# A change to a kernel

A Trainium2 kernel in raw Bass. Each change is traced through the code before it is run; then its result is given, and at the end why.

## The inputs

From the reference program:

~~~python
kernel_name = 'mk_adaln_attn_ffn_d1_seqx_r8_0429c1'
~~~

The reference program's inputs, by name, type and shape:

~~~text
x: float32 [8, 128, 256]
cond_2048: float32 [8, 256]
L0_cond_rms_weight: float32 [256]
L0_cond_Wk: float32 [256, 256]
L0_cond_Wo: float32 [256, 256]
L0_cond_ln_gamma: float32 [256]
L0_cond_ln_beta: float32 [256]
L0_attn_Wq: float32 [256, 2048]
L0_attn_Wk: float32 [256, 2048]
L0_attn_Wv: float32 [256, 2048]
L0_attn_Wo: float32 [2048, 256]
L0_attn_lambda_init: float32 [16]
L0_cond2_W_ih: float32 [256, 768]
L0_cond2_W_hh: float32 [256, 768]
L0_cond2_b_ih: float32 [768]
L0_cond2_b_hh: float32 [768]
L0_ffn_gate_W_packed: int32 [2048, 128]
L0_ffn_gate_scales: float32 [2048, 8]
L0_ffn_up_W_packed: int32 [2048, 128]
L0_ffn_up_scales: float32 [2048, 8]
L0_ffn_down_W_packed: int32 [256, 1024]
L0_ffn_down_scales: float32 [256, 64]
~~~

## The kernel

This version passes the check below. Parts that the changes do not touch are left out, as marked.

~~~python
from contextlib import ExitStack
import numpy as np
import concourse.bass as bass
from concourse import mybir
F32 = mybir.dt.float32
BF16 = mybir.dt.bfloat16
F32R = mybir.dt.float32r
I32 = mybir.dt.int32
ALU = mybir.AluOpType
ACT = mybir.ActivationFunctionType
AX = mybir.AxisListType.X
P = 128
B, T, D = 8, 128, 256
KT = D // P
NBLK = 8
BLK = T // NBLK
H = 16
HD = 128
HHD = HD // 2
SCALE = 1.0 / float(np.sqrt(HHD))
GB = 4
NG = B // GB
UNITS = NG * H
PAIRS = UNITS // 2
W4 = GB * T
MLP = 2048
MT = MLP // P
QB = 32
PK = 3 * P
NQ = 2 * PK // QB
GATES = 3 * D
STEPS = 16
CHUNKS = T // STEPS
QD = 32
NQD = P // QD
FQ = D // NQD
TOK = STEPS * B
NJ = 4
MJ = MT // NJ
BLOCKS = [("last", MJ - 1), ("gate", 0), ("up", 0), ("turn", 0), ("gate", 1), ("in", 0), ("up", 1), ("down", 0),
          ("in", 1), ("gate", 2), ("up", 2), ("down", 1), ("gate", 3), ("up", 3), ("down", 2)]
PIECES = {("in", 0): 2 * KT, ("in", 1): KT, ("turn", 0): 1}
def plan_slots():
    pieces = [(kind, j, i) for kind, j in BLOCKS for i in range(PIECES.get((kind, j), NJ))]
    slots, ends = [[] for _ in range(STEPS)], {}
    for at, (kind, j, i) in enumerate(pieces):
        slot = at * STEPS // len(pieces)
        slots[slot].append((kind, j, i))
        ends[kind, j] = slot
    return slots, ends
SLOTS, ENDS = plan_slots()
SQUARE_AT = [ENDS["gate", j] + 1 for j in range(MJ)]
TANH_AT = [max(SQUARE_AT[j] + 1, ENDS["up", j] + 1) for j in range(MJ)]
GATES_AT = [ENDS["in", i] + 1 for i in range(2)]
FINISH_AT = ENDS["last", MJ - 1] + 1
ROWS_AT = ENDS["turn", 0]
HALF = STEPS // 2
EPS_RMS = 1e-6
EPS_LN = 1e-6
MASKED = -1e30
GELU_A = 0.044715
GELU_C = 0.7978845608028654
def build(nc, x, cond, rms_weight, Wk_c, Wo_c, ln_gamma, ln_beta, Wq, Wk, Wv, Wo, lambda_init,
          W_ih, W_hh, b_ih, b_hh, gate_W, gate_s, up_W, up_s, down_W, down_s, out):
    ctx = ExitStack()
    with ctx:
        def sb(name, shape, dt=F32):
            return ctx.enter_context(nc.sbuf_tensor(name, shape, dt))
        def sem(name):
            return ctx.enter_context(nc.semaphore(name))
        bank = [ctx.enter_context(nc.psum_tensor(f"bank{i}", [P, 512], F32)) for i in range(8)]
# ... lines 72 to 103 left out
        row_p = sb("row_p", [1, B, NBLK])
        weighted = sb("weighted", [P, KT, B * NBLK])
        attendedT = sb("attendedT", [P, KT, B])
        proj = sb("proj", [B, D])
        stats = sb("stats", [P, B, 6])
        meanvar = sb("meanvar", [P, B, 2])
        var_e = sb("var_e", [P, B])
        std = sb("std", [P, B])
        rstd = sb("rstd", [P, B])
        xT = sb("xT", [P, KT, B, T])
        hT = sb("hT", [P, KT, B * T])
        lam = sb("lam", [P, H])
        lam_e = sb("lam_e", [P, H])
        lam_1 = sb("lam_1", [P, H])
        lam_r = sb("lam_r", [P, H])
        neg_lam = sb("neg_lam", [P, H])
        wqkv = [sb(f"wqkv{i}", [P, 3, KT, HD]) for i in range(2)]
        wo = [sb(f"wo{i}", [P, D]) for i in range(2)]
        w_hi = sb("w_hi", [P, 2, KT, HD], F32R)
        w_lo = sb("w_lo", [P, 2, KT, HD], F32R)
        h_hi, h_lo = (nc.alloc_sbuf_tensor_at(name, [P, NG, KT, W4], F32R, offset=x_at + i * 4 * B * D)
                      for i, name in enumerate(("h_hi", "h_lo")))
        qT = sb("qT", [P, W4])
        kT = sb("kT", [P, W4])
        v = [sb(f"v{i}", [P, GB, HD]) for i in range(2)]
        neg_max = sb("neg_max", [P, 2, GB])
        exps = sb("exps", [P, 2, GB, T])
        sums = sb("sums", [P, 2, GB])
        rsums = sb("rsums", [P, 2, GB])
        coef2 = sb("coef2", [P, GB])
        probs1 = sb("probs1", [P, GB, T])
        diff = sb("diff", [P, GB, T])
        diffT = sb("diffT", [P, W4])
        attT = sb("attT", [P, W4])
        x2T = sb("x2T", [P, KT, T, B])
        packed = sb("packed", [P, 3, P], I32)
        scales = sb("scales", [P, NQ])
        code = sb("code", [P, PK, 2], I32)
        sign = sb("sign", [P, PK, 2], I32)
        line2 = sb("line2", [P, PK, 2])
        line3 = sb("line3", [P, PK, 2])
        mag = sb("mag", [P, PK, 2])
        value = sb("value", [P, PK, 2])
        wscaled = sb("wscaled", [P, NQ, QB])
        wguT = sb("wguT", [P, 2 * KT, MLP])
        wdT = sb("wdT", [P, MT, D])
        wih = sb("wih", [P, KT, GATES])
        whh = sb("whh", [P, KT, GATES])
        gate_bias = sb("gate_bias", [P, GATES])
        bias_h = sb("bias_h", [P, 2 * D])
        x_chunk = sb("x_chunk", [P, KT, TOK])
        gates_next = sb("gates_next", [P, NQD, 3 * FQ])
        gates = x_xn.rearrange("p a b d -> p (a b d)").rearrange("p (t f) -> p t f", t=STEPS)
        bias_hn = sb("bias_hn", [P, FQ])
# ... lines 158 to 173 left out
        wc_in, row_in, gru_in = sem("wc_in"), sem("row_in"), sem("gru_in")
        consts = sem("consts")
        pool_zero = sem("pool_zero")
        wcT_mm, wcT_ev_v, wcT_ev_a = sem("wcT_mm"), sem("wcT_ev_v"), sem("wcT_ev_a")
        blocks_mm, blocks_ev = sem("blocks_mm"), sem("blocks_ev")
        dot_done, h_ready = sem("dot_done"), sem("h_ready")
        xT_mm, xT_ev = sem("xT_mm"), sem("xT_ev")
        keys_mm, ssq_done, rms_done = sem("keys_mm"), sem("ssq_done"), sem("rms_done")
        ms_done, score_done, score_mm = sem("ms_done"), sem("score_done"), sem("score_mm")
        rows_done, rexp_done, probs_done = sem("rows_done"), sem("rexp_done"), sem("probs_done")
        bcast_mm, att_done, proj_mm, proj_ev = sem("bcast_mm"), sem("att_done"), sem("proj_mm"), sem("proj_ev")
        projb_mm, var_done, std_done, xn_done = sem("projb_mm"), sem("var_done"), sem("std_done"), sem("xn_done")
        hT_mm, hT_ev = sem("hT_mm"), sem("hT_ev")
        lam_exp, lam_done = sem("lam_exp"), sem("lam_done")
        dve1 = sem("dve1")
        wqkv_in = [sem(f"wqkv_in{i}") for i in range(2)]
        wo_in = [sem(f"wo_in{i}") for i in range(2)]
        packed_in, bias_in = sem("packed_in"), sem("bias_in")
        q_mm, k_mm, v_mm, s_mm = sem("q_mm"), sem("k_mm"), sem("v_mm"), sem("s_mm")
        t_mm, wo_mm, o_mm = sem("t_mm"), sem("wo_mm"), sem("o_mm")
        w_hi_done, w_lo_done, h_hi_done, h_lo_done = sem("w_hi_done"), sem("w_lo_done"), sem("h_hi_done"), sem("h_lo_done")
        q_ev, k_ev, v_ev, t_ev, o_ev = sem("q_ev"), sem("k_ev"), sem("v_ev"), sem("t_ev"), sem("o_ev")
        max_done, exp_done = sem("max_done"), sem("exp_done")
        rsum_done, coef_done, diff_done = sem("rsum_done"), sem("coef_done"), sem("diff_done")
        bits_done, lines_done, mag_done = sem("bits_done"), sem("lines_done"), sem("mag_done")
        value_done, wscaled_done, deq_mm, deq_ev = sem("value_done"), sem("wscaled_done"), sem("deq_mm"), sem("deq_ev")
        y_ev = sem("y_ev")
        step_mm, rz_act, n_act = sem("step_mm"), sem("rz_act"), sem("n_act")
        rhn_done, npre_done, zc_done, zn_done = sem("rhn_done"), sem("npre_done"), sem("zc_done"), sem("zn_done")
        hrow_done, h_zero, ab_in = sem("hrow_done"), sem("h_zero"), sem("ab_in")
        preset_rz, preset_n = sem("preset_rz"), sem("preset_n")
        half_in = [sem(f"half_in{i}") for i in range(2)]
        gates_set = sem("gates_set")
        x_chunk_done, gates_mm, gates_ev = sem("x_chunk_done"), sem("gates_mm"), sem("gates_ev")
        hchunk_done = sem("hchunk_done")
        gate_mm, up_mm, down_mm = sem("gate_mm"), sem("up_mm"), sem("down_mm")
        sq_done, arg_done, tanh_done = sem("sq_done"), sem("arg_done"), sem("tanh_done")
        lin_done, inter_done, fin_done = sem("lin_done"), sem("inter_done"), sem("fin_done")
        tr_mm, tr_ev, stored = sem("tr_mm"), sem("tr_ev"), sem("stored")
        def cols(b, n, k):
            return bank[b][:, 0:n * k].rearrange("p (n k) -> p n k", n=n)
        QB_, KB_, VB_, SB_, TO_, YB_ = 0, 1, 2, (3, 4), 5, (6, 7)
        RZ_, N_, GATE_, UP_, DOWN_, TR_ = 0, 1, (2, 3), (4, 5), 6, 7
        n_rows = 3
        block = ctx.enter_context(nc.Block())
        def attention(eng, step):
            for g in range(NG):
                first, last = g * H // 2, (g + 1) * H // 2 - 1
                for p in (first,):
                    for par in range(2):
                        step(p, 2 * p + par, par, g)
                with eng.Fori(first + 1, last) as p:
                    for par in range(2):
                        step(p, p * 2 + par, par, g)
                for par in range(2):
                    step(last, 2 * last + par, par, g)
        def chunks(eng, chunk):
            chunk(0, True, False, True, False)
            chunk(1, True, True, True, False)
            with eng.Fori(2, CHUNKS - 1) as c:
                chunk(c, True, True, True, True)
            chunk(CHUNKS - 1, True, True, False, True)
            chunk(CHUNKS, False, True, False, True)
        @block.sync
        def _(sp):
            x_src = x.rearrange("b t d -> t b d")
            for i in range(2):
                sp.dma_start(x_sb[:, i * GB:(i + 1) * GB, :], x_src[:, i * GB:(i + 1) * GB, :]).then_inc(x_in[i], 16)
            def load_wqkv(u, par, h):
                if not (isinstance(u, int) and u < 2):
                    sp.wait_ge(v_mm, u - 1)
                for i, w in enumerate((Wq, Wk, Wv)):
                    src = w.rearrange("(k p) n -> p k n", p=P)
                    sp.dma_start(wqkv[par][:, i, :, :], src[:, :, bass.ds(h * HD, HD)]).then_inc(wqkv_in[par], 16)
            def load_wo(u, par, h):
                if not (isinstance(u, int) and u < 2):
                    sp.wait_ge(wo_mm, u - 1)
                sp.dma_start(wo[par][:, :], Wo[bass.ds(h * HD, HD), :]).then_inc(wo_in[par], 16)
            def load_packed(p):
                if not (isinstance(p, int) and p < 1):
                    sp.wait_ge(wscaled_done, p)
                sp.dma_start(packed[:, 0, :], gate_W[bass.ds(p * P, P), :]).then_inc(packed_in, 16)
                sp.dma_start(packed[:, 1, :], up_W[bass.ds(p * P, P), :]).then_inc(packed_in, 16)
                sp.dma_start(packed[:, 2, :].rearrange("p (k m) -> p k m", k=KT),
                             down_W.rearrange("(k p) m -> p k m", p=P)[:, :, bass.ds(p * (P // 2), P // 2)]).then_inc(packed_in, 16)
                sp.dma_start(scales[:, 0:8], gate_s[bass.ds(p * P, P), :]).then_inc(packed_in, 16)
                sp.dma_start(scales[:, 8:16], up_s[bass.ds(p * P, P), :]).then_inc(packed_in, 16)
                sp.dma_start(scales[:, 16:24].rearrange("p (k m) -> p k m", k=KT),
                             down_s.rearrange("(k p) m -> p k m", p=P)[:, :, bass.ds(p * 4, 4)]).then_inc(packed_in, 16)
            load_wqkv(0, 0, 0)
            load_wqkv(1, 1, 1)
            load_packed(0)
            sp.dma_start(wih[:, :, :], W_ih.rearrange("(k p) n -> p k n", p=P)).then_inc(gru_in, 16)
            b_ih_row, b_hh_row = (b.rearrange("(a n) -> a n", a=1) for b in (b_ih, b_hh))
            sp.dma_start(gate_bias[:, :], b_ih_row.broadcast_to([P, GATES])).then_inc(gru_in, 16)
            sp.dma_start(bias_h[:, :], b_hh_row[:, 0:2 * D].broadcast_to([P, 2 * D])).then_inc(gru_in, 16)
            for j in range(NQD):
                n0 = 2 * D + j * FQ
                sp.dma_start(bias_hn[j * QD:(j + 1) * QD, :],
                             b_hh_row[:, n0:n0 + FQ].broadcast_to([QD, FQ])).then_inc(bias_in, 16)
            sp.wait_ge(h_zero, 1)
            for j in range(NQD):
                sp.dma_start(whh[j * QD:(j + 1) * QD, :, :],
                             W_hh[j * FQ:(j + 1) * FQ, :].rearrange("(k i) n -> i k n", i=QD)).then_inc(gru_in, 16)
                sp.dma_start(h_row[j * QD:j * QD + B, :], cond[:, j * FQ:(j + 1) * FQ]).then_inc(gru_in, 16)
            def step(p, u, par, g):
                h = u - g * H
                if isinstance(u, int) and h >= H - 2:
                    if g < NG - 1:
                        load_wqkv(u + 2, par, h + 2 - H)
                else:
                    load_wqkv(u + 2, par, h + 2)
                load_wo(u, par, h)
                if par == 1 and not (isinstance(p, int) and p == PAIRS - 1):
                    load_packed(p + 1)
            attention(sp, step)
            def load_gates(c, half):
                if isinstance(c, int) and c == 0:
                    sp.wait_ge(gates_set, 1)
                elif half == 0:
                    sp.wait_ge(preset_n, c * STEPS - HALF)
                else:
                    sp.wait_ge(preset_n, c * STEPS)
                sp.wait_ge(gates_ev, 2 * c + 2)
                rows = slice(half * HALF * B, (half + 1) * HALF * B)
                for j in range(NQD):
                    sp.dma_start(gates[j * QD:j * QD + B, half * HALF:(half + 1) * HALF, 0:3 * FQ],
                                 gates_next[rows, j, :]).then_inc(half_in[half], 16)
            load_gates(0, 0)
            load_gates(0, 1)
            def store(c, gru, mlp, more, end):
                if end:
                    store_chunk(c - 2)
                if more:
                    load_gates(c + 1, 0)
                    load_gates(c + 1, 1)
            def store_chunk(f):
                sp.wait_ge(tr_ev, f + 1)
                sp.dma_start(out[:, bass.ds(f * STEPS, STEPS), :], out_sb[:, :]).then_inc(stored, 16)
            chunks(sp, store)
            store_chunk(CHUNKS - 1)
            sp.wait_ge(stored, 16 * CHUNKS)
        @block.gpsimd
        def _(pool):
            pool.memset(ident[:, :], 0.0).then_inc(pool_zero, 1)
            pool.memset(mask[:, :, :], 0.0).then_inc(pool_zero, 1)
            pool.memset(block_of[:, :], 1.0).then_inc(pool_zero, 1)
            pool.memset(batch_of[:, :, :], 0.0).then_inc(pool_zero, 1)
            pool.memset(h_row[:, :], 0.0).then_inc(h_zero, 1)
            pool.memset(ones_row[:, :], 1.0).then_inc(consts, 1)
            pool.wait_ge(pool_zero, 4)
            pool.affine_select(out=ident[:, :], in_=ident[:, :], compare_op=ALU.not_equal, fill=1.0, base=0,
                               pattern=[[-1, P]], channel_multiplier=1).then_inc(pool_zero, 1)
            pool.affine_select(out=mask[:, :, :], in_=mask[:, :, :], compare_op=ALU.is_ge, fill=MASKED, base=0,
                               pattern=[[0, GB], [-1, T]], channel_multiplier=1).then_inc(consts, 1)
            pool.affine_select(out=block_of[:, :], in_=block_of[:, :], compare_op=ALU.is_ge, fill=0.0, base=0,
                               pattern=[[-BLK, NBLK]], channel_multiplier=1).then_inc(pool_zero, 1)
            pool.affine_select(out=batch_of[:, :, :], in_=batch_of[:, :, :], compare_op=ALU.not_equal, fill=1.0,
                               base=0, pattern=[[-1, B], [0, P]], channel_multiplier=1).then_inc(consts, 1)
            pool.wait_ge(pool_zero, 6)
            pool.tensor_copy(ident_h[:, :], ident[:, :]).then_inc(consts, 1)
            pool.affine_select(out=block_of[:, :], in_=block_of[:, :], compare_op=ALU.is_ge, fill=0.0,
                               base=BLK - 1, pattern=[[BLK, NBLK]], channel_multiplier=-1).then_inc(consts, 1)
            def split_weights(u, par):
                pool.wait_ge(w_hi_done, u + 1)
                pool.tensor_tensor(w_lo[:, :, :, :], wqkv[par][:, 0:2, :, :], w_hi[:, :, :, :].bitcast(F32),
                                   ALU.subtract).then_inc(w_lo_done, 1)
            def step(p, u, par, g):
                if not (isinstance(u, int) and u == UNITS - 1):
                    split_weights(u + 1, 1 - par)
            split_weights(0, 0)
            attention(pool, step)
            pool.wait_ge(k_mm, UNITS)
            pool.wait_ge(bias_in, 16 * NQD)
            pool.memset(gates[:, :, 0:3 * FQ], 0.0)
            pool.tensor_copy(gates[:, :, 3 * FQ:4 * FQ],
                             bias_hn[:, :].unsqueeze(1).broadcast_to([P, STEPS, FQ])).then_inc(gates_set, 1)
        NCONST = 5
        NGRU = 3 + 2 * NQD
        @block.tensor
        def _(pe):
            pe.wait_ge(consts, NCONST)
            pe.wait_ge(wc_in, 32)
            for i, (w, b) in enumerate(((wk_c, 0), (wo_c, 1))):
                dst = cols(b, KT, D)
                for c in range(KT):
                    for r in range(KT):
                        last = pe.transpose(dst[:, c, r * P:(r + 1) * P], w[:, r, c * P:(c + 1) * P], ident[:, :])
                last.then_inc(wcT_mm, 1)
            blk = bank[2][:, 0:KT * B * NBLK].rearrange("p (k b n) -> p k b n", k=KT, b=B)
            for b in range(B):
                if b % GB == 0:
                    pe.wait_ge(x_in[b // GB], 16)
                for k in range(KT):
                    last = pe.matmul(blk[:, k, b, :], x_sb[:, b, k * P:(k + 1) * P], block_of[:, :],
                                     start=True, stop=True)
            last.then_inc(blocks_mm, 1)
            pe.wait_ge(blocks_ev, 1)
# ... lines 372 to 385 left out
            pe.matmul(bank[0][:, 0:B * NBLK], ones_row[:, :], row_p.rearrange("a b n -> a (b n)"),
                      start=True, stop=True).then_inc(bcast_mm, 1)
            pe.wait_ge(att_done, 1)
            pe.wait_ge(wcT_ev_a, 1)
# ... lines 390 to 395 left out
            for b in range(B):
                last = pe.matmul(cols(4 + b // 2, 2, D)[:, b % 2, :], batch_of[:, b, :], proj[:, :],
                                 start=True, stop=True)
                if b % 2:
                    last.then_inc(projb_mm, 1)
# ... lines 401 to 409 left out
            def keep_warm(b, n):
                for _ in range(n):
                    pe.matmul(bank[b][:, :], ident_h[:, :], mask.rearrange("p b s -> p (b s)"), start=True, stop=True)
            def project(p, u, par, g):
                w = wqkv[par]
                pe.wait_ge(w_lo_done, u + 1)
                for i, (b, done) in enumerate(((QB_, q_mm), (KB_, k_mm))):
                    for k in range(KT):
                        for n, (w_part, h_part) in enumerate(((w_hi, h_hi), (w_hi, h_lo), (w_lo, h_hi))):
                            last = pe.matmul(bank[b][:, :], w_part[:, i, k, :], h_part[:, g, k, :],
                                             start=(k == 0 and n == 0), stop=(k == KT - 1 and n == 2))
                    last.then_inc(done, 1)
                pe.wait_ge(wqkv_in[par], p * 48 + 48)
                if not (isinstance(u, int) and u == 0):
                    pe.wait_ge(v_ev, u)
                if not (isinstance(u, int) and u <= 2):
                    pe.wait_ge(deq_ev, 2 * (p - 1 + par) - 1)
                for b in range(GB):
                    for k in range(KT):
                        t0 = (g * GB + b) * T
                        last = pe.matmul(bank[VB_][:, b * HD:(b + 1) * HD], hT[:, k, t0:t0 + T], w[:, 2, k, :],
                                         start=(k == 0), stop=(k == KT - 1))
                last.then_inc(v_mm, 1)
            def turn_weights(p):
                pe.wait_ge(wscaled_done, p + 1)
                src = wscaled.rearrange("p n q -> p (n q)")
                for n in range(2):
                    last = pe.transpose(bank[VB_][:, n * P:(n + 1) * P], src[:, (4 + n) * P:(5 + n) * P], ident[:, :])
                last.then_inc(deq_mm, 1)
                for n in range(4):
                    last = pe.transpose(bank[TO_][:, n * P:(n + 1) * P], src[:, n * P:(n + 1) * P], ident[:, :])
                last.then_inc(deq_mm, 1)
            def project_out(u, par, f, start, stop):
                if f == 0:
                    pe.wait_ge(wo_in[par], (u - par) * 8 + 16)
                    pe.wait_ge(o_ev, u + 1)
                last = pe.matmul(bank[YB_[f]][:, :], wo[par][:, f * P:(f + 1) * P], attT[:, :],
                                 start=start, stop=stop, skip_group_check=True)
                if f == KT - 1:
                    last.then_inc(wo_mm, 1)
            def step(p, u, par, g):
                at = u - g * H if isinstance(u, int) else -1
                pe.wait_ge(q_ev, u + 1)
                pe.wait_ge(k_ev, u + 1)
                if not (isinstance(u, int) and u == 0):
                    pe.wait_ge(exp_done, 2 * u)
                for i in range(2):
                    pe.matmul(bank[SB_[i]][:, :], ident_h[:, :], mask.rearrange("p b s -> p (b s)"),
                              start=True, stop=False, skip_group_check=True)
                for b in range(GB):
                    for i in range(2):
                        rows = slice(i * HHD, (i + 1) * HHD)
                        last = pe.matmul(bank[SB_[i]][:, b * T:(b + 1) * T], qT[rows, b * T:(b + 1) * T],
                                         kT[rows, b * T:(b + 1) * T], start=False, stop=(b == GB - 1),
                                         skip_group_check=True)
                last.then_inc(s_mm, 1)
                if par == 0 and not (isinstance(p, int) and p == 0):
                    pe.wait_ge(v_ev, u + 1)
                    pe.wait_ge(o_ev, u)
                    turn_weights(p - 1)
                if not (isinstance(u, int) and u == UNITS - 1):
                    project(p + par, u + 1, 1 - par, g + (at == H - 1))
                else:
                    keep_warm(QB_, 24)
                out_of = not (isinstance(u, int) and u == 0)
                if out_of:
                    if at == 1 and g > 0:
                        pe.wait_ge(y_ev, g)
                    project_out(u - 1, 1 - par, 0, start=(at == 1), stop=(at == 0))
                if not (isinstance(p, int) and p == 0):
                    pe.wait_ge(deq_ev, 2 * p)
                for b in range(GB):
                    if b % 2 == 0:
                        pe.wait_ge(diff_done, 2 * u + (b // 2 + 1))
                    last = pe.transpose(bank[TO_][:, b * T:(b + 1) * T], diff[:, b, :], ident[:, :])
                last.then_inc(t_mm, 1)
                if out_of:
                    project_out(u - 1, 1 - par, 1, start=(at == 1), stop=(at == 0))
                pe.wait_ge(t_ev, u + 1)
                pe.wait_ge(v_ev, u + 1)
                for b in range(GB):
                    last = pe.matmul(bank[TO_][:, b * T:(b + 1) * T], v[par][:, b, :], diffT[:, b * T:(b + 1) * T],
                                     start=True, stop=True)
                last.then_inc(o_mm, 1)
            project(0, 0, 0, 0)
            attention(pe, step)
            for f in range(KT):
                project_out(UNITS - 1, 1, f, start=False, stop=True)
            turn_weights(PAIRS - 1)
            pe.wait_ge(gru_in, 16 * NGRU)
            pe.wait_ge(y_ev, NG)
            pe.wait_ge(deq_ev, 2 * PAIRS)
            def gates_in(c, part, i):
                g, k = i // KT, i % KT
                if i == 0:
                    pe.wait_ge(x_chunk_done, c + 1)
                    if part == 1:
                        pe.wait_ge(gates_ev, 2 * c + 1)
                    elif not (isinstance(c, int) and c <= 2):
                        pe.wait_ge(tr_ev, c - 2)
                n0 = (2 * part + g) * D
                last = pe.matmul(bank[TR_][:, g * D:(g + 1) * D], x_chunk[:, k, :], wih[:, k, n0:n0 + D],
                                 start=(k == 0), stop=(k == KT - 1))
                if i == PIECES["in", part] - 1:
                    last.then_inc(gates_mm, 1)
            def recur(t, s):
                for b, at, first, n, preset in ((RZ_, 0, 0, 2, preset_rz), (N_, FQ, 2, 1, preset_n)):
                    pe.wait_ge(preset, t + 1)
                    for k in range(KT):
                        for j in range(NQD):
                            last = pe.matmul(bank[b][j * QD:(j + 1) * QD, at:at + n * FQ],
                                             ring[:, (s - 1) % STEPS, k, :],
                                             whh[:, k, :].rearrange("p (g f) -> p g f", g=3)[:, first:first + n,
                                                                                             j * FQ:(j + 1) * FQ],
                                             start=False, stop=(k == KT - 1), skip_group_check=True,
                                             tile_position=(0, j * QD))
                    last.then_inc(step_mm, 1)
            def hidden(f, j, n, up):
                if n == 0 and j == 0 and not up:
                    pe.wait_ge(hchunk_done, f + 1)
                if n == 0 and not up and not (isinstance(f, int) and f == 0 and j < 2):
                    pe.wait_ge(inter_done, f * MJ + max(j - 1, 0))
                dst = bank[(UP_ if up else GATE_)[j % 2]]
                m = NJ * j + n
                for k in range(KT):
                    last = pe.matmul(dst[:, n * TOK:(n + 1) * TOK], wguT[:, (KT if up else 0) + k, m * P:(m + 1) * P],
                                     hchunk[:, k, :], start=(k == 0), stop=(k == KT - 1))
                if n == NJ - 1:
                    last.then_inc(up_mm if up else gate_mm, 1)
            def down(f, j, n):
                if n == 0:
                    pe.wait_ge(inter_done, f * MJ + (j + 1))
                    if j == 0 and not (isinstance(f, int) and f == 0):
                        pe.wait_ge(fin_done, f)
                m = NJ * j + n
                for o in range(KT):
                    last = pe.matmul(bank[DOWN_][:, o * TOK:(o + 1) * TOK], wdT[:, m, o * P:(o + 1) * P],
                                     inter[j % 2][:, n * TOK:(n + 1) * TOK], start=(m == 0 and o == 0),
                                     stop=(m == MT - 1), skip_group_check=True)
                if n == NJ - 1:
                    last.then_inc(down_mm, 1)
            def turn_out(f):
                pe.wait_ge(fin_done, f + 1)
                if not (isinstance(f, int) and f >= CHUNKS - 2):
                    pe.wait_ge(gates_ev, 2 * f + 6)
                else:
                    pe.wait_ge(tr_ev, f)
                for o in range(KT):
                    last = pe.transpose(bank[TR_][:, o * P:(o + 1) * P],
                                        fin[:, o, :, :].rearrange("p b t -> p (b t)"), ident[:, :])
                last.then_inc(tr_mm, 1)
# ... lines 561 to 590 left out
        def _(act):
# ... lines 592 to 601 left out
            act.wait_ge(wcT_mm, 2)
            act.activation(woT_c[:, :, :], cols(1, KT, D), ACT.Copy).then_inc(wcT_ev_a, 1)
            act.wait_ge(dot_done, 1)
            act.activation(junk64a[:, :], bank[3][0:B * NBLK, 0:D], ACT.Square, accum_out=ssq[:, :]).then_inc(ssq_done, 1)
            act.wait_ge(xT_mm, 1)
            xT_flat = xT.rearrange("p k b t -> p (k b t)")
            for n in range(2):
                act.activation(xT_flat[:, n * 512:(n + 1) * 512], bank[4 + n][:, :], ACT.Copy).then_inc(xT_ev, 1)
            act.wait_ge(ms_done, 1)
            act.activation(rms[:, :], ms[:, :], ACT.Sqrt).then_inc(rms_done, 1)
            for n in range(2, 4):
                act.activation(xT_flat[:, n * 512:(n + 1) * 512], bank[4 + n][:, :], ACT.Copy).then_inc(xT_ev, 1)
            act.wait_ge(rows_done, 1)
            act.activation(row_e[:, :, :], row_s[:, :, :], ACT.Exp).then_inc(rexp_done, 1)
# ... lines 616 to 618 left out
            for g in range(NG):
                act.wait_ge(hT_mm, g + 1)
                for k in range(KT):
                    for dst, done in ((hT[:, k, g * W4:(g + 1) * W4], hT_ev), (h_hi[:, g, k, :], h_hi_done)):
                        act.activation(dst, bank[NG * k + g][:, :], ACT.Identity, bias=beta[:, k:k + 1],
                                       scale=gamma[:, k:k + 1]).then_inc(done, 1)
            def split_weights(p, par):
                act.wait_ge(wqkv_in[par], p * 48 + 48)
                act.activation(w_hi[:, :, :, :], wqkv[par][:, 0:2, :, :], ACT.Copy).then_inc(w_hi_done, 1)
            def queries_keys_values(p, u, par, last):
                act.wait_ge(q_mm, u + 1)
                act.activation(qT[:, :], bank[QB_][:, :], ACT.Copy, scale=SCALE).then_inc(q_ev, 1)
                act.wait_ge(k_mm, u + 1)
                act.activation(kT[:, :], bank[KB_][:, :], ACT.Copy).then_inc(k_ev, 1)
                if not last:
                    split_weights(p + par, 1 - par)
                act.wait_ge(v_mm, u + 1)
                act.activation(v[par][:, :, :], cols(VB_, GB, HD), ACT.Copy).then_inc(v_ev, 1)
            def keep_weights(p, part):
                act.wait_ge(deq_mm, 2 * p + (part + 1))
                dst, src = ((wdT[:, bass.ds(p, 1), :].rearrange("p a d -> p (a d)"), bank[VB_][:, 0:D]),
                            (wguT[:, :, bass.ds(p * P, P)], cols(TO_, 2 * KT, P)))[part]
                act.activation(dst, src, ACT.Copy).then_inc(deq_ev, 1)
            def step(p, u, par, g):
                if not (isinstance(u, int) and u == 0):
                    act.wait_ge(diff_done, 2 * u)
                for i in range(2):
                    act.wait_ge(max_done, 2 * u + (i + 1))
                    for b in range(GB):
                        last = act.activation(exps[:, i, b, :], bank[SB_[i]][:, b * T:(b + 1) * T], ACT.Exp,
                                              bias=neg_max[:, i, b:b + 1], scale=1.0,
                                              accum_out=sums[:, i, b:b + 1])
                    last.then_inc(exp_done, 1)
                    if par == 0 and not (isinstance(p, int) and p == 0):
                        keep_weights(p - 1, i)
                if not (isinstance(u, int) and u == UNITS - 1):
                    queries_keys_values(p + par, u + 1, 1 - par, isinstance(u, int) and u == UNITS - 2)
                act.wait_ge(t_mm, u + 1)
                act.activation(diffT[:, :], bank[TO_][:, :], ACT.Copy).then_inc(t_ev, 1)
            split_weights(0, 0)
            queries_keys_values(0, 0, 0, False)
            attention(act, step)
            for part in range(2):
                keep_weights(PAIRS - 1, part)
            def preset_rz_gates(s):
                act.activation(bank[RZ_][:, 0:2 * FQ], gates[:, s, FQ:3 * FQ], ACT.Copy).then_inc(preset_rz, 1)
            def preset_n_gates(s):
                ends = gates[:, s, :].rearrange("p (g f) -> p g f", g=4)[:, 0::3, :]
                act.activation(cols(N_, 2, FQ), ends, ACT.Copy).then_inc(preset_n, 1)
            act.preload_act_table(ACT.Sigmoid)
            act.wait_ge(y_ev, NG)
            act.wait_ge(half_in[0], 16 * NQD)
            preset_rz_gates(0)
            preset_n_gates(0)
            def chunk(c, gru, mlp, more, end):
                f = c - 1
                if mlp:
                    act.wait_ge(h_ready, c * STEPS + 1)
                    if not (isinstance(f, int) and f == 0):
                        act.wait_ge(up_mm, f * MJ)
                    act.activation(hchunk.rearrange("p k (t b) -> p t k b", b=B), ring[:, :, :, 0:B],
                                   ACT.Copy).then_inc(hchunk_done, 1)
                for s in range(STEPS):
                    if gru:
# ... lines 683 to 711 left out
            def rows_out(f):
                act.wait_ge(tr_mm, f + 1)
                if not (isinstance(f, int) and f == 0):
                    act.wait_ge(stored, 16 * f)
                act.activation(out_sb[:, :], bank[TR_][:, 0:D], ACT.Copy).then_inc(tr_ev, 1)
            chunks(act, chunk)
            rows_out(CHUNKS - 1)
        @block.vector
        def _(dve):
            mark = [0]
            def then(ins):
                mark[0] += 1
                ins.then_inc(dve1, 1)
                dve.wait_ge(dve1, mark[0])
# ... lines 726 to 746 left out
            dve.tensor_tensor(row_s[:, :, :], row, row_max[:, :].unsqueeze(2).broadcast_to([1, B, NBLK]),
                              ALU.subtract).then_inc(rows_done, 1)
            dve.wait_ge(rexp_done, 1)
            then(dve.tensor_reduce(row_sum[:, :], row_e[:, :, :], AX, ALU.add))
# ... lines 751 to 773 left out
            for b in range(B):
                dve.tensor_scalar(xn[:, b, :], xn[:, b, :], meanvar[:, b, 0:1], rstd[:, b:b + 1], ALU.subtract,
                                  ALU.mult).then_inc(xn_done, 1)
            dve.wait_ge(hT_mm, NG)
            for g in range(NG):
                for k in range(KT):
                    dve.wait_ge(h_hi_done, g * KT + k + 1)
                    dve.tensor_tensor(h_lo[:, g, k, :], hT[:, k, g * W4:(g + 1) * W4], h_hi[:, g, k, :].bitcast(F32),
                                      ALU.subtract).then_inc(h_lo_done, 1)
            def codes(p):
                dve.wait_ge(packed_in, p * 96 + 96)
                src = packed.rearrange("p a n -> p (a n)")
                dve.tensor_scalar(code[:, :, 0], src, 7, None, ALU.bitwise_and).then_inc(bits_done, 1)
                dve.tensor_scalar(code[:, :, 1], src, 4, 7, ALU.logical_shift_right, ALU.bitwise_and).then_inc(bits_done, 1)
                dve.tensor_scalar(sign[:, :, 0], src, 8, 28, ALU.bitwise_and, ALU.logical_shift_left).then_inc(bits_done, 1)
                dve.tensor_scalar(sign[:, :, 1], src, 128, 24, ALU.bitwise_and, ALU.logical_shift_left).then_inc(bits_done, 1)
            def magnitudes(p):
                dve.wait_ge(bits_done, 4 * p + 4)
                dve.tensor_scalar(line2[:, :, :], code[:, :, :], 1.0, -2.0, ALU.mult, ALU.add).then_inc(lines_done, 1)
                dve.tensor_scalar(line3[:, :, :], code[:, :, :], 2.0, -8.0, ALU.mult, ALU.add).then_inc(lines_done, 1)
                dve.wait_ge(lines_done, 2 * p + 2)
                dve.scalar_tensor_tensor(out=mag[:, :, :], in0=code[:, :, :], scalar=0.5, in1=line2[:, :, :],
                                         op0=ALU.mult, op1=ALU.max).then_inc(mag_done, 1)
                dve.wait_ge(mag_done, 2 * p + 1)
                dve.tensor_tensor(mag[:, :, :], mag[:, :, :], line3[:, :, :], ALU.max).then_inc(mag_done, 1)
            def weights(p):
                dve.wait_ge(mag_done, 2 * p + 2)
                dve.tensor_tensor(value[:, :, :].bitcast(I32), mag[:, :, :].bitcast(I32), sign[:, :, :],
                                  ALU.bitwise_or).then_inc(value_done, 1)
                dve.wait_ge(value_done, p + 1)
                if not (isinstance(p, int) and p == 0):
                    dve.wait_ge(deq_mm, 2 * p)
                blocks = value.rearrange("p (n q) i -> p n (q i)", n=NQ)
                scale = scales[:, :].unsqueeze(2).broadcast_to([P, NQ, QB])
                nb = D // QB
                for a in range(2):
                    own = slice(a * nb, (a + 1) * nb)
                    dve.tensor_tensor(wscaled[:, own, :].rearrange("p (k j) q -> p j k q", k=KT),
                                      blocks[:, own, :].rearrange("p (j k) q -> p j k q", k=KT),
                                      scale[:, own, :].rearrange("p (j k) q -> p j k q", k=KT), ALU.mult)
                dve.tensor_tensor(wscaled[:, 2 * nb:, :], blocks[:, 2 * nb:, :], scale[:, 2 * nb:, :],
                                  ALU.mult).then_inc(wscaled_done, 1)
            def step(p, u, par, g):
                h = u - g * H
                dve.wait_ge(s_mm, u + 1)
                if not (isinstance(u, int) and u == 0):
                    dve.wait_ge(exp_done, 2 * u)
                for i in range(2):
                    dve.tensor_reduce(neg_max[:, i, :], cols(SB_[i], GB, T), AX, ALU.max, negate=True).then_inc(max_done, 1)
                if par == 0:
                    codes(p)
                else:
                    weights(p)
                for i in range(2):
                    dve.wait_ge(exp_done, 2 * u + (i + 1))
                    dve.reciprocal(rsums[:, i, :], sums[:, i, :]).then_inc(rsum_done, 1)
                    dve.wait_ge(rsum_done, 2 * u + (i + 1))
                    if i == 0:
                        for b in range(GB):
                            dve.tensor_scalar(probs1[:, b, :], exps[:, 0, b, :], rsums[:, 0, b:b + 1], None, ALU.mult)
                dve.tensor_scalar(coef2[:, :], rsums[:, 1, :], neg_lam[:, bass.ds(h, 1)], None, ALU.mult).then_inc(coef_done, 1)
                dve.wait_ge(coef_done, u + 1)
                for b in range(GB):
                    last = dve.scalar_tensor_tensor(out=diff[:, b, :], in0=exps[:, 1, b, :], scalar=coef2[:, b:b + 1],
                                                    in1=probs1[:, b, :], op0=ALU.mult, op1=ALU.add)
                    if b % 2:
                        last.then_inc(diff_done, 1)
                if par == 0:
                    magnitudes(p)
                dve.wait_ge(o_mm, u + 1)
                dve.tensor_copy(attT[:, :], bank[TO_][:, :]).then_inc(o_ev, 1)
                if isinstance(u, int) and u == H:
                    residual(0)
            def residual(g):
                dve.wait_ge(wo_mm, (g + 1) * H)
                for k in range(KT):
                    last = dve.tensor_tensor(x2T[:, k, :, g * GB:(g + 1) * GB].rearrange("p t b -> p b t"),
                                             cols(YB_[k], GB, T), xT[:, k, g * GB:(g + 1) * GB, :], ALU.add)
                last.then_inc(y_ev, 1)
            attention(dve, step)
            dve.wait_ge(gru_in, 16 * NGRU)
            then(dve.tensor_tensor(gate_bias[:, 0:2 * D], gate_bias[:, 0:2 * D], bias_h[:, :], ALU.add))
            dve.transpose(ring[:, STEPS - 1, :, :].rearrange("p k q -> p (k q)"), h_row[:, :]).then_inc(h_ready, 1)
            residual(1)
            def tokens(c):
                if not (isinstance(c, int) and c == 0):
                    dve.wait_ge(gates_mm, 2 * c)
                for half in range(2):
                    last = dve.tensor_copy(
                        x_chunk[:, :, half * HALF * B:(half + 1) * HALF * B].rearrange("p k (b t) -> p k b t", b=B),
                        x2T[:, :, bass.ds(c * STEPS + half * HALF, HALF), :].rearrange("p k t b -> p k b t"))
                last.then_inc(x_chunk_done, 1)
            def gates_out(c, part):
                if part == 0 and not (isinstance(c, int) and c == 0):
                    for half in range(2):
                        dve.wait_ge(half_in[half], c * (16 * NQD))
                dve.wait_ge(gates_mm, 2 * c + (part + 1))
                g0, g1 = ((0, 2), (2, 3))[part]
                dst = gates_next.rearrange("p j (g f) -> p g j f", g=3)
                for g in range(g0, g1):
                    last = dve.tensor_tensor(dst[:, (g + 1) % 3, :, :],
                                             bank[TR_][:, (g - g0) * D:(g - g0 + 1) * D].rearrange("p (j f) -> p j f", j=NQD),
                                             gate_bias[:, g * D:(g + 1) * D].rearrange("p (j f) -> p j f", j=NQD), ALU.add)
                last.then_inc(gates_ev, 1)
# ... lines 878 to 928 left out
            def finish(f):
                dve.wait_ge(down_mm, f * MJ + MJ)
                if not (isinstance(f, int) and f == 0):
                    dve.wait_ge(tr_mm, f)
                for o in range(KT):
                    last = dve.tensor_tensor(fin[:, o, :, :].rearrange("p b t -> p t b"),
                                             bank[DOWN_][:, o * TOK:(o + 1) * TOK].rearrange("p (t b) -> p t b", b=B),
                                             x2T[:, o, bass.ds(f * STEPS, STEPS), :], ALU.add)
                last.then_inc(fin_done, 1)
            chunks(dve, chunk)
            finish(CHUNKS - 1)
_INS = ['x', 'cond_2048', 'L0_cond_rms_weight', 'L0_cond_Wk', 'L0_cond_Wo', 'L0_cond_ln_gamma', 'L0_cond_ln_beta',
# ... lines 941 to 944 left out
_OUTS = [((8, 128, 256), 'float32')]
def kernel(**inputs):
# ... lines 947 to 949 left out
    from concourse.bass_utils import run_bass_kernel_spmd as _run
    nc = _bacc.Bacc("TRN2", target_bir_lowering=False, num_devices=1)
    arrays, args = {}, []
    for name in _INS:
        a = _np.ascontiguousarray(inputs[name])
        arrays[f"in_{name}_dram"] = a
        args.append(nc.dram_tensor(f"in_{name}_dram", a.shape, _mybir.dt.from_np(a.dtype), kind="ExternalInput").ap())
    for i, (shape, dtype) in enumerate(_OUTS):
        dt = _mybir.dt.from_np(_np.dtype(dtype))
        args.append(nc.dram_tensor(f"out_{i}_dram", shape, dt, kind="ExternalOutput").ap())
# ... lines 960 to 964 left out
~~~

## The check

Each version is built for the chip and then run in the instruction-level simulator with its race detector on. The run must end, and the outputs must be finite and agree with the reference within bounds. A version can fail by a data race, a semaphore race, a deadlock, NaN or inf, wrong values, a read of memory that it has not written, or a refusal by the build. The simulator fills memory that was never written with NaN and refuses most reads of bytes that still belong to an earlier tile. The race detector takes semaphore waits and drains, with what follows from them, as order. Queue order serves between TensorE's matmuls and transposes, except in the row-tile case below; on another engine it does not order a compute instruction's write after an earlier compute instruction's read, whatever the distance. It also counts as data races, when nothing orders them, two engines on one PSUM bank and 32-partition quadrant, reads included; two matmuls from different row tiles of one tiling mode into one bank and quadrant; and two Pool instructions in which different Q7 cores both read or both write the same 16 partitions, the cores being counted from each operand's start partition. A wait on an engine's compute instruction covers its earlier compute instructions. Most reads of SBUF or PSUM bytes last written under another tensor's name are refused, padding included.

## Change 1, to the kernel above

~~~diff
--- before.py
+++ after.py
@@ -121,6 +121,10 @@
         wo = [sb(f"wo{i}", [P, D]) for i in range(2)]
         w_hi = sb("w_hi", [P, 2, KT, HD], F32R)
         w_lo = sb("w_lo", [P, 2, KT, HD], F32R)
+        wo_hi = sb("wo_hi", [P, D], F32R)
+        wo_lo = sb("wo_lo", [P, D], F32R)
+        att_hi = sb("att_hi", [P, W4], F32R)
+        att_lo = sb("att_lo", [P, W4], F32R)
         h_hi, h_lo = (nc.alloc_sbuf_tensor_at(name, [P, NG, KT, W4], F32R, offset=x_at + i * 4 * B * D)
                       for i, name in enumerate(("h_hi", "h_lo")))
         qT = sb("qT", [P, W4])
@@ -134,7 +138,6 @@
         probs1 = sb("probs1", [P, GB, T])
         diff = sb("diff", [P, GB, T])
         diffT = sb("diffT", [P, W4])
-        attT = sb("attT", [P, W4])
         x2T = sb("x2T", [P, KT, T, B])
         packed = sb("packed", [P, 3, P], I32)
         scales = sb("scales", [P, NQ])
@@ -191,6 +194,7 @@
         packed_in, bias_in = sem("packed_in"), sem("bias_in")
         q_mm, k_mm, v_mm, s_mm = sem("q_mm"), sem("k_mm"), sem("v_mm"), sem("s_mm")
         t_mm, wo_mm, o_mm = sem("t_mm"), sem("wo_mm"), sem("o_mm")
+        wo_hi_done, wo_lo_done, o_hi = sem("wo_hi_done"), sem("wo_lo_done"), sem("o_hi")
         w_hi_done, w_lo_done, h_hi_done, h_lo_done = sem("w_hi_done"), sem("w_lo_done"), sem("h_hi_done"), sem("h_lo_done")
         q_ev, k_ev, v_ev, t_ev, o_ev = sem("q_ev"), sem("k_ev"), sem("v_ev"), sem("t_ev"), sem("o_ev")
         max_done, exp_done = sem("max_done"), sem("exp_done")
@@ -247,7 +251,7 @@
                     sp.dma_start(wqkv[par][:, i, :, :], src[:, :, bass.ds(h * HD, HD)]).then_inc(wqkv_in[par], 16)
             def load_wo(u, par, h):
                 if not (isinstance(u, int) and u < 2):
-                    sp.wait_ge(wo_mm, u - 1)
+                    sp.wait_ge(wo_lo_done, u - 1)
                 sp.dma_start(wo[par][:, :], Wo[bass.ds(h * HD, HD), :]).then_inc(wo_in[par], 16)
             def load_packed(p):
                 if not (isinstance(p, int) and p < 1):
@@ -339,6 +343,8 @@
                 pool.tensor_tensor(w_lo[:, :, :, :], wqkv[par][:, 0:2, :, :], w_hi[:, :, :, :].bitcast(F32),
                                    ALU.subtract).then_inc(w_lo_done, 1)
             def step(p, u, par, g):
+                pool.wait_ge(wo_hi_done, u + 1)
+                pool.tensor_tensor(wo_lo[:, :], wo[par][:, :], wo_hi[:, :].bitcast(F32), ALU.subtract).then_inc(wo_lo_done, 1)
                 if not (isinstance(u, int) and u == UNITS - 1):
                     split_weights(u + 1, 1 - par)
             split_weights(0, 0)
@@ -439,12 +445,13 @@
                 for n in range(4):
                     last = pe.transpose(bank[TO_][:, n * P:(n + 1) * P], src[:, n * P:(n + 1) * P], ident[:, :])
                 last.then_inc(deq_mm, 1)
-            def project_out(u, par, f, start, stop):
+            def project_out(u, f, start, stop):
                 if f == 0:
-                    pe.wait_ge(wo_in[par], (u - par) * 8 + 16)
+                    pe.wait_ge(wo_lo_done, u + 1)
                     pe.wait_ge(o_ev, u + 1)
-                last = pe.matmul(bank[YB_[f]][:, :], wo[par][:, f * P:(f + 1) * P], attT[:, :],
-                                 start=start, stop=stop, skip_group_check=True)
+                for n, (w_part, o_part) in enumerate(((wo_hi, att_hi), (wo_hi, att_lo), (wo_lo, att_hi))):
+                    last = pe.matmul(bank[YB_[f]][:, :], w_part[:, f * P:(f + 1) * P], o_part[:, :],
+                                     start=(start and n == 0), stop=(stop and n == 2), skip_group_check=True)
                 if f == KT - 1:
                     last.then_inc(wo_mm, 1)
             def step(p, u, par, g):
@@ -475,7 +482,7 @@
                 if out_of:
                     if at == 1 and g > 0:
                         pe.wait_ge(y_ev, g)
-                    project_out(u - 1, 1 - par, 0, start=(at == 1), stop=(at == 0))
+                    project_out(u - 1, 0, start=(at == 1), stop=(at == 0))
                 if not (isinstance(p, int) and p == 0):
                     pe.wait_ge(deq_ev, 2 * p)
                 for b in range(GB):
@@ -484,7 +491,7 @@
                     last = pe.transpose(bank[TO_][:, b * T:(b + 1) * T], diff[:, b, :], ident[:, :])
                 last.then_inc(t_mm, 1)
                 if out_of:
-                    project_out(u - 1, 1 - par, 1, start=(at == 1), stop=(at == 0))
+                    project_out(u - 1, 1, start=(at == 1), stop=(at == 0))
                 pe.wait_ge(t_ev, u + 1)
                 pe.wait_ge(v_ev, u + 1)
                 for b in range(GB):
@@ -494,7 +501,7 @@
             project(0, 0, 0, 0)
             attention(pe, step)
             for f in range(KT):
-                project_out(UNITS - 1, 1, f, start=False, stop=True)
+                project_out(UNITS - 1, f, start=False, stop=True)
             turn_weights(PAIRS - 1)
             pe.wait_ge(gru_in, 16 * NGRU)
             pe.wait_ge(y_ev, NG)
@@ -655,6 +662,12 @@
                     queries_keys_values(p + par, u + 1, 1 - par, isinstance(u, int) and u == UNITS - 2)
                 act.wait_ge(t_mm, u + 1)
                 act.activation(diffT[:, :], bank[TO_][:, :], ACT.Copy).then_inc(t_ev, 1)
+                act.wait_ge(wo_in[par], (u - par) * 8 + 16)
+                if not (isinstance(u, int) and u == 0):
+                    act.wait_ge(wo_mm, u)
+                act.activation(wo_hi[:, :], wo[par][:, :], ACT.Copy).then_inc(wo_hi_done, 1)
+                act.wait_ge(o_mm, u + 1)
+                act.activation(att_hi[:, :], bank[TO_][:, :], ACT.Copy).then_inc(o_hi, 1)
             split_weights(0, 0)
             queries_keys_values(0, 0, 0, False)
             attention(act, step)
@@ -820,10 +833,6 @@
                     dve.wait_ge(exp_done, 2 * u)
                 for i in range(2):
                     dve.tensor_reduce(neg_max[:, i, :], cols(SB_[i], GB, T), AX, ALU.max, negate=True).then_inc(max_done, 1)
-                if par == 0:
-                    codes(p)
-                else:
-                    weights(p)
                 for i in range(2):
                     dve.wait_ge(exp_done, 2 * u + (i + 1))
                     dve.reciprocal(rsums[:, i, :], sums[:, i, :]).then_inc(rsum_done, 1)
@@ -839,9 +848,12 @@
                     if b % 2:
                         last.then_inc(diff_done, 1)
                 if par == 0:
+                    codes(p)
                     magnitudes(p)
-                dve.wait_ge(o_mm, u + 1)
-                dve.tensor_copy(attT[:, :], bank[TO_][:, :]).then_inc(o_ev, 1)
+                else:
+                    weights(p)
+                dve.wait_ge(o_hi, u + 1)
+                dve.tensor_tensor(att_lo[:, :], bank[TO_][:, :], att_hi[:, :].bitcast(F32), ALU.subtract).then_inc(o_ev, 1)
                 if isinstance(u, int) and u == H:
                     residual(0)
             def residual(g):
~~~

### Trace

1. The hunks in order.
   - `wo_hi`, `wo_lo` ([P, 256] F32R) and `att_hi`, `att_lo` ([P, 512] F32R) are added: 6 KiB per partition.
   - `attT` (2 KiB) is removed, a net growth of 4 KiB.
   - Semaphores `wo_hi_done`, `wo_lo_done` and `o_hi` are added.
   - SP: `load_wo` waits on `wo_lo_done` instead of `wo_mm`.
   - Pool: `step` gets a wait on `wo_hi_done` and a subtract into `wo_lo`, ahead of `split_weights(u + 1, ...)`.
   - PE: `project_out` drops `par`, waits on `wo_lo_done`, and runs three matmuls per f into banks 6 and 7. Its three call sites follow.
   - ACT: the end of `step` gets a copy `wo[par]` to `wo_hi` and a copy of bank 5 to `att_hi`.
   - DVE: `codes` and `weights` move from before the reciprocals to after `diff`. The evacuation becomes a subtract into `att_lo`, behind `o_hi`.

2. Operands and space. The DVE subtract has one PSUM input, bank 5, and one SBUF input, `att_hi`, so the Trainium skill's PSUM rule of at most one PSUM tensor input is met. The Pool subtract reads and writes SBUF only. Each matmul has 128 stationary columns and 512 moving columns into one bank. The SBUF total cannot be formed from the printed lines. No operand objection appears.

3. Is `wo[par]` overwritten while it is read? `load_wo(u)` waits for `wo_lo_done` at u - 1, which is the Pool subtract of unit u - 2. That subtract waited on `wo_hi_done` u - 1, so the ACT read of unit u - 2 is finished too. For u = 2 the wait is 1, unit 0's subtract. ACT's own wait `(u - par) * 8 + 16` gives 16, 16, 32, and for u = 31 it gives 256, the sixteenth load of slot 1. Both sides count correctly.

4. Are the split buffers reused too early? ACT writes `wo_hi` and `att_hi` for unit u after `act.wait_ge(wo_mm, u)`, which means that `project_out(u - 1, 1, ...)` has completed. PE entered that unit after `wo_lo_done` u and `o_ev` u, so the Pool read of `wo_hi` and the DVE read of `att_hi` are behind as well. Pool's `wo_lo` write follows `wo_hi_done` u + 1, and DVE's `att_lo` write follows `o_hi` u + 1. Both ACT instructions come after `wo_mm` u. The reuse is ordered by transitive waits.

5. Bank 5 (`TO_`): does the second reader collide with the first, or with PE? ACT reads after `o_mm` u + 1, and DVE reads after `o_hi` u + 1, so they are in turn. PE's next write there is either `turn_weights`, behind `pe.wait_ge(o_ev, u)` in step u, or the `diff` transposes, behind `project_out(u - 1, 0, ...)` with its wait for `o_ev` u, or after the loop `turn_weights(PAIRS - 1)`, behind `project_out(UNITS - 1, f, ...)` with its wait for `o_ev` 32. ACT's next read there follows a PE write that had that wait. The bank has one user at a time.

6. The moved DVE blocks. `codes(p)` waits for `packed_in` p * 96 + 96, and `load_packed(p)` waited for `wscaled_done` p, so every reader of `code`, `sign`, `mag` and `value` in pair p - 1 has finished. `magnitudes(p)` then waits for `bits_done` 4p + 4. `weights(p)` in unit 2p + 1 waits for `deq_mm` 2p, issued by `turn_weights(p - 1)` in PE step 2p. PE needs `wscaled_done` p + 1 only in step 2p + 2. The move preserves these dependencies.

7. What does the new Pool wait hold back? The Pool `step` now runs in this order:
   - `pool.wait_ge(wo_hi_done, u + 1)`
   - the subtract into `wo_lo`
   - `split_weights(u + 1, 1 - par)`, which gives `w_lo_done` u + 2

   Before the loop, `split_weights(0, 0)` brings `w_lo_done` to 1. In step 0 Pool therefore stops until `wo_hi_done` reaches 1, with `w_lo_done` still 1.

8. Who raises `wo_hi_done` to 1? Only ACT, by `act.activation(wo_hi[:, :], wo[par][:, :], ACT.Copy)`, near the end of ACT step 0. Ahead of it on ACT's queue stands `queries_keys_values(p + par, u + 1, ...)`, here with u + 1 = 1. Its first line is `act.wait_ge(q_mm, u + 1)`, a wait for `q_mm` at 2.

9. Who raises `q_mm` to 2? PE's `project(0, 0, 0, 0)` before the loop gives 1, after `w_lo_done` reached 1. The second increment comes from `project(p + par, u + 1, 1 - par, ...)` in PE step 0, which opens with `pe.wait_ge(w_lo_done, u + 1)`, for unit 1 a wait for `w_lo_done` at 2. Pool provides that only after step 7's wait.

   The ring is: Pool waits for ACT's `wo_hi_done` 1, ACT waits for PE's `q_mm` 2, and PE waits for Pool's `w_lo_done` 2.

10. Could another increment or an earlier exit open the ring? `w_lo_done` is raised only in Pool's `split_weights`, and `q_mm` only in `project`. In step 0 the calls are with plain integers, and the guards `u == UNITS - 1` (31) on Pool, PE and ACT do not skip anything. ACT's `w_hi` for unit 1 is not the obstacle: `queries_keys_values(0, 0, 0, False)` already ran `split_weights(0, 1)`, so `w_hi_done` is 2. Pool simply does not reach its wait for it, since a queue takes its instructions in order. The middle trips have the same ring at every u; trip 0 already stops.

11. Does anything fail before that point? Up to step 0 the changed code has executed nothing on the new buffers. DVE can finish the `diff` of unit 0 and `codes(0)` with `magnitudes(0)`, each behind its own waits. It then waits for `o_hi` 1, which ACT cannot give. PE has issued the scores of unit 0 and no `project_out`. No new access races before the stop.

12. Weighing. The buffer reuse, bank 5, the `wo` loads and the moved dequantisation are all ordered. The ring in step 9 does not depend on timing: it holds on every schedule, in the first unit, so a hang among Pool, ACT and PE is the forecast. The left-out lines touch `chunk` and the prologue, not these steps.

Verdict before the run: it deadlocks (chance of passing: 2 in 100).

### Result

The version deadlocked.

~~~text
DeadlockException: Deadlock detected!
simulate(): machine quiescent with 41 timeline(s) still parked — deadlock:
  core 0 I-3327: parked on SemWait { wait: SyncWait { sync_type: semaphore, id: 144, ant_name: Some("q_mm"), wait_mode: sem_ge_imm, wait_value: Some(2), wait_reg: None }, receive_overhead_ns: 8 }
  core 0 I-410: parked on SemWait { wait: SyncWait { sync_type: semaphore, id: 151, ant_name: Some("wo_hi_done"), wait_mode: sem_ge_imm, wait_value: Some(1), wait_reg: None }, receive_overhead_ns: 35 }
[cut]
~~~

## Trying a fix

Steps 7 to 9 found this fault. I-3327 is parked on `q_mm` 2, which is ACT's wait, and I-410 on `wo_hi_done` 1, which is Pool's. The rest of the message is cut. Pool must give `w_lo_done` u + 2 before it stops for `wo_hi_done` u + 1.

~~~diff
--- before.py
+++ after.py
@@ -344,8 +344,8 @@
                                    ALU.subtract).then_inc(w_lo_done, 1)
             def step(p, u, par, g):
+                if not (isinstance(u, int) and u == UNITS - 1):
+                    split_weights(u + 1, 1 - par)
                 pool.wait_ge(wo_hi_done, u + 1)
                 pool.tensor_tensor(wo_lo[:, :], wo[par][:, :], wo_hi[:, :].bitcast(F32), ALU.subtract).then_inc(wo_lo_done, 1)
-                if not (isinstance(u, int) and u == UNITS - 1):
-                    split_weights(u + 1, 1 - par)
             split_weights(0, 0)
             attention(pool, step)
~~~

ACT raises `w_hi_done` to u + 2 in step u - 1, so Pool's split for unit u + 1 can run and PE's `project` proceeds. `wo_lo_done` u + 1 is needed only in PE step u + 1 and by `load_wo(u + 2)`, so no ring replaces the old one. Reuse of `wo_lo` stays behind `wo_mm` u, and the counts are unchanged. What remains is a fault beyond the old stop, such as a numerical one in the split output product. Chance of passing: 90 in 100.

The patched version passed the check.

The run confirms that the ring is gone and no second fault follows; the patched version was not run on a chip. It cures the fault with every part of the change kept. Given up: Pool's split for unit u + 2 stays behind `wo_hi_done` u + 1. "needed only in PE step u + 1": unit 31's is needed after the loop. "in step u - 1": for u = 0 the `w_hi` copy runs before the loop.

## Why change 1 failed

The rule comes from the code: each queue meets its waits in program order, so a ring of waits that rests on that order holds on every schedule. In the passing kernel, `split_weights` was all that Pool did in a step, so no wait on a later ACT instruction stood before it. A chip would hang too (not run): the Trainium skill's page on debugging hangs names an unsatisfiable set of semaphore waits as a cause.

The trace in hindsight. The forecast was right. Step 9 decided it by closing the ring, and the message bears out two of its three waits. Step 6's "only in step 2p + 2" does not hold for pair 15, whose `turn_weights` comes after the loop; the forecast did not rest on it. Recounted: `wo_in` waits 16, 16, 32 and 256; growth 6 KiB less 2 KiB is 4 KiB; `w_hi_done` is 2 before the loop. The patched version keeps the buffers, `wo` loads, bank 5 order and moved dequantisation of steps 2 to 6 untouched, so its pass supports those closures in the simulator. The ring of steps 7 to 10 rests on printed lines alone; step 12's remark on the left-out lines did not decide it.

To carry over. When a change puts a new wait ahead of existing work in an engine's queue, follow that wait's producer back through its own queue and the engines it waits on, and check that none needs the work now delayed.
